# A change to a kernel

A Trainium2 kernel in Tile. Each change is traced through the code before it is run; then its result is given, and at the end why.

## The inputs

From the reference program:

~~~python
kernel_name = 'mk_adaln_ffn_d1_seqx_r4_f74301'
_drawn_inputs = setup_inputs
def setup_inputs(seed: int=0):
    np.random.seed(seed)
    _w = jnp.asarray
    def _rec_inputs():
        import jax
        import jax.numpy as jnp
        _rk = jax.random.key(seed)
        x = -1.394e-06 + 0.9999 * jax.random.normal(jax.random.fold_in(_rk, 1), (16, 256, 512), jnp.float32)
        _lenS = 256 - jax.random.randint(jax.random.fold_in(_rk, 7), (16,), 0, max(1, 256 // 4) + 1, jnp.int32)
        _lenS2 = 256 - jax.random.randint(jax.random.fold_in(_rk, 8), (16,), 0, max(1, 256 // 4) + 1, jnp.int32)
        cond_2048 = -0.00499425 + 1.0058 * jax.random.normal(jax.random.fold_in(_rk, 11), (16, 512), jnp.float32)
        return (x, cond_2048)
    x, cond_2048 = _rec_inputs()
    def _L0_cond_setup():
        import jax, jax.numpy as jnp
        import numpy as np
        B, T, D = (16, 128, 512)
        key = jax.random.key(seed)
        k0, k1, k2, k3 = jax.random.split(key, 4)
        scale = 1.0 / np.sqrt(D)
        return {'initial_state': jax.random.normal(k0, (B, D), jnp.float32), 'inputs': jax.random.normal(k1, (B, T, D), jnp.float32), 'W_ih': jax.random.normal(k2, (D, 3 * D), jnp.float32) * scale, 'W_hh': jax.random.normal(k3, (D, 3 * D), jnp.float32) * scale, 'b_ih': jnp.zeros((3 * D,), jnp.float32), 'b_hh': jnp.zeros((3 * D,), jnp.float32)}
    _L0_cond_all = _L0_cond_setup()
    _L0_cond_in = {k: v for k, v in _L0_cond_all.items() if k in ('W_ih', 'W_hh', 'b_ih', 'b_hh')}
    del _L0_cond_all
    def _L0_ffn_setup():
        import jax, jax.numpy as jnp
        import numpy as np
        IN_F, OUT_F = (512, 512)
        N_EXPERTS, RANK, TOP_K = (8, 128, 2)
        key = jax.random.key(seed)
        k_x, k_r, k_a, k_b = jax.random.split(key, 4)
        hidden_states = jax.random.normal(k_x, (4, 1024, IN_F), dtype=jnp.float32)
        router_w = jax.random.normal(k_r, (IN_F, N_EXPERTS), dtype=jnp.float32) * IN_F ** (-0.5)
        Wa = jax.random.normal(k_a, (N_EXPERTS, IN_F, RANK), dtype=jnp.float32) * IN_F ** (-0.5)
        Wb = jax.random.normal(k_b, (N_EXPERTS, RANK, OUT_F), dtype=jnp.float32) * RANK ** (-0.5)
        return {'hidden_states': hidden_states, 'router_w': router_w, 'Wa': Wa, 'Wb': Wb}
    _L0_ffn_all = _L0_ffn_setup()
    _L0_ffn_in = {k: v for k, v in _L0_ffn_all.items() if k in ('router_w', 'Wa', 'Wb')}
    del _L0_ffn_all
    return {'x': x, 'cond_2048': cond_2048, 'L0_cond_W_ih': _L0_cond_in['W_ih'], 'L0_cond_W_hh': _L0_cond_in['W_hh'], 'L0_cond_b_ih': _L0_cond_in['b_ih'], 'L0_cond_b_hh': _L0_cond_in['b_hh'], 'L0_ffn_router_w': _L0_ffn_in['router_w'], 'L0_ffn_Wa': _L0_ffn_in['Wa'], 'L0_ffn_Wb': _L0_ffn_in['Wb']}
def setup_inputs(seed=0):
    import zlib
    import numpy as np
    out = dict(_drawn_inputs(seed))
    spreads = {'L0_cond_b_ih': (0.0, 0.1), 'L0_cond_b_hh': (0.0, 0.1)}
    factors = {}
    for name, (base, spread) in spreads.items():
        noise = np.random.default_rng([zlib.crc32(name.encode()), seed]).standard_normal(out[name].shape)
        drawn = base * np.exp(spread * noise) if base else spread * noise
        out[name] = jnp.asarray(drawn.astype(out[name].dtype))
    for name, factor in factors.items():
        out[name] = (out[name] * factor).astype(out[name].dtype)
    return out
~~~

## The kernel

This version passes the check below. Parts that the changes do not touch are left out, as marked.

~~~python
from contextlib import ExitStack
import concourse.bass as bass
import concourse.tile as tile
from concourse import mybir
from concourse.masks import make_identity, make_upper_triangular
from concourse._compat import with_exitstack
FP = mybir.dt.float32
I32 = mybir.dt.int32
ORDER = mybir.DependencyInfo(
    mybir.DependencyClass.NoSync, mybir.DependencyReason.DATA
)
SYNC = mybir.DependencyInfo(
    mybir.DependencyClass.Sync, mybir.DependencyReason.DATA
)
AF = mybir.ActivationFunctionType
ALU = mybir.AluOpType
AX = mybir.AxisListType
PSUM = bass.MemoryType.PSUM
P = 128
TS = 8
CHUNKS = [7, 11, 7, 4]
LAG = 10
EARLY = list(range(82, 128, 4))
ROOM = {
    "ps": 3, "xg": 4, "wg": 4, "xt": 2, "at": 2, "yg": 2, "xr": 3, "a": 1, "aT": 1,
    "hc": 1, "load": 2, "copy": 1, "turn": 2, "early": 2,
}
def keep_order(tc):
    last = {}
    for ins in list(tc.nc.cur_bb.bb.instructions):
        if ins.engine in last:
            tc.add_manual_dep(ins, last[ins.engine], ORDER, reason="order")
        last[ins.engine] = ins.name
# ... lines 34 to 47 left out
):
    nc = tc.nc
    pe, dve, act, pool, sp = nc.tensor, nc.vector, nc.scalar, nc.gpsimd, nc.sync
    B, T, D = x.shape
    E, _, R = wa.shape
    NJ = D // P
    NQ = P // 32
    NB = T // TS
    NM = TS // 2
    G = 3 * D
    HE = E // 2
    const = ctx.enter_context(tc.tile_pool(name="const", bufs=1))
    xp = ctx.enter_context(tc.tile_pool(name="xp", bufs=2))
    xtp = ctx.enter_context(tc.tile_pool(name="xtp", bufs=3))
    stp = ctx.enter_context(tc.tile_pool(name="stp", bufs=3))
    rwp = ctx.enter_context(tc.tile_pool(name="rwp", bufs=2))
    chk = ctx.enter_context(tc.tile_pool(name="chk", bufs=2))
    slb = ctx.enter_context(tc.tile_pool(name="slb", bufs=4))
    dram = ctx.enter_context(
        tc.tile_pool(name="dram", bufs=2, space=bass.MemoryType.DRAM)
    )
    dramc = ctx.enter_context(
        tc.tile_pool(name="dramc", bufs=1, space=bass.MemoryType.DRAM)
    )
    moe = ctx.enter_context(tc.tile_pool(name="moe", bufs=2))
    ps_g = ctx.enter_context(tc.tile_pool(name="ps_g", bufs=1, space=PSUM))
    ps_b = ctx.enter_context(tc.tile_pool(name="ps_b", bufs=3, space=PSUM))
    ps_r = ctx.enter_context(tc.tile_pool(name="ps_r", bufs=1, space=PSUM))
    def big(name):
        return ps_b.tile([P, 512], FP, tag="big", name=name)
    xs = {}
    def load_x(i):
        xt = xp.tile([P, NM, P], FP, tag="x", name=f"x_{i}")
        for j in range(NJ):
            for s in range(2):
                p0 = 32 * j + 16 * s
                sp.dma_start(
                    xt[p0 : p0 + B],
                    x[:, i * TS + s : (i + 1) * TS : 2, j * P : (j + 1) * P],
                )
        xs[i] = xt
    load_x(0)
    h0 = const.tile([P, P], FP, name="h0")
    dve.memset(h0, 0.0)
    for j in range(NJ):
        act.dma_start(
            h0[32 * j + 16 : 32 * j + 32, :], cond[:, j * P : (j + 1) * P]
        )
    b_rows = {}
    for side, src in enumerate((b_ih, b_hh)):
        for g in (0, 2, 1):
            tag = ("xg", "wbg")[side]
            b_rows[side, g] = slb.tile([1, D], FP, tag=tag, name=f"b_{side}_{g}")
            act.dma_start(b_rows[side, g], src[None, g * D : (g + 1) * D])
    def load_w(name, src):
        w = const.tile([P, NQ, G], FP, name=name)
        for q in range(NQ):
            for j in range(NJ):
                d0 = j * P + q * 32
                sp.dma_start(w[32 * j : 32 * j + 32, q, :], src[d0 : d0 + 32, :])
        return w
    wih = load_w("wih", w_ih)
    whh = load_w("whh", w_hh)
    load_x(1)
    wr_sb = const.tile([P, NQ, E], FP, name="wr_sb")
    wa_sb = const.tile([P, NQ, E, R], FP, name="wa_sb")
    for j in range(NJ):
        sp.dma_start(
            wr_sb[32 * j : 32 * j + 32, :, :],
            router_w[j * P : (j + 1) * P, :].rearrange("(q c) e -> c q e", c=32),
        )
        for q in range(NQ):
# ... lines 120 to 124 left out
    wb_sb = const.tile([P, E, D], FP, name="wb_sb")
    sp.dma_start(wb_sb, wb.rearrange("e r f -> r e f"))
    zero = const.tile([P, 512], FP, name="zero")
    pool.memset(zero, 0.0)
    ones = const.tile([P, 1], FP, name="ones")
    pool.memset(ones, 1.0)
    half = const.tile([P, 1], FP, name="half")
    pool.memset(half, 0.5)
    ident = const.tile([P, P], FP, name="ident")
    make_identity(nc, ident)
    upper = const.tile([P, P], FP, name="upper")
    make_upper_triangular(nc, upper, val=1.0, diag=False)
    ones_sq = const.tile([P, P], FP, name="ones_sq")
    pool.memset(ones_sq, 1.0)
    KM = max(CHUNKS)
    SM = max((2 * P * k + (P - 1) * E) // P for k in CHUNKS)
    pages = const.tile([P, KM], FP, name="pages")
    for k in range(KM):
        pool.memset(pages[:, k : k + 1], float(P * k))
    count = const.tile([P, SM], FP, name="count")
    for k in range(SM):
        pool.memset(count[:, k : k + 1], float(k))
    before = const.tile([P, E, E], FP, name="before")
    pool.memset(before, 0.0)
    for e in range(1, E):
        pool.memset(before[:, e, 0:e], 1.0)
    x_slots = [
        dramc.tile([SM * P, D], FP, name=f"x_slots_{n}") for n in range(2)
# ... lines 153 to 157 left out
    def clear(n, k):
        ins = sp.dma_start(x_slots[n][k * P : (k + 1) * P, :], zero).ins
        x_users[n].append(ins.name)
    hists = []
    for n in range(3):
        hist = const.tile([P, TS, NQ, 48], FP, name=f"hist_{n}")
        pool.memset(hist, 0.0)
        hists.append(hist)
    rt = ps_r.tile([P, 512], FP, name="rt")
    pe.matmul(rt, lhsT=zero[:, 0:P], rhs=zero, start=True, stop=True)
    banks = []
    for n in range(2):
        pair = []
        for what in ("rn", "z"):
            g = ps_g.tile([P, 512], FP, name=f"{what}_{n}")
            for j in range(NJ):
                pe.matmul(
                    g[32 * j : 32 * j + 32, :], lhsT=zero[:, 0:32], rhs=zero,
                    start=True, stop=True,
                )
            pair.append(g)
        banks.append(pair)
    bias = const.tile([P, 4, P], FP, name="bias")
    bias_ps = big("bias_ps")
    for n, parts in enumerate((((0, 0), (1, 0)), ((1, 2),), ((0, 2),), ((0, 1), (1, 1)))):
        for k, (side, g) in enumerate(parts):
            for j in range(NJ):
                pe.matmul(
                    bias_ps[32 * j : 32 * j + 32, n * P : (n + 1) * P],
                    lhsT=ones_sq[0:1, 0:32],
                    rhs=b_rows[side, g][:, j * P : (j + 1) * P],
                    start=(k == 0), stop=(k == len(parts) - 1),
                )
    act.copy(bias.rearrange("p g d -> p (g d)"), bias_ps)
    xts = {}
    early = {}
    seeds = []
    def seed(m):
        if m < T // 2:
            src = early.pop(m) if m in EARLY else bias
            for n, b in enumerate((src[:, 0:3, :], src[:, 3:4, :])):
                b = b.rearrange("p g d -> p (g d)")
                ins = act.copy(banks[m % 2][n][:, 0 : b.shape[1]], b).ins
                if seeds:
                    tc.add_manual_dep(ins, seeds[-1].name, SYNC, reason="seen")
                seeds.append(ins)
    def trans_x(m):
        if m < T // 2 and m not in EARLY:
            xt = xtp.tile([P, NQ, 32], FP, tag="xT", name=f"xT_{m}")
            dve.transpose(
                xt.rearrange("p q c -> p (q c)"), xs[m // NM][:, m % NM, :]
            )
            xts[m] = xt
    def gate_in(m, q, seen=None):
        if m in EARLY:
            return
        w = wih[:, q, :].rearrange("p (g j d) -> p g j d", g=3, j=NJ)
        rn, zb = banks[m % 2]
        for j in range(NJ):
            pe.matmul(
                rn[32 * j : 32 * j + 32, 0 : 3 * P].rearrange(
                    "p (g d) -> p g d", g=3
                )[:, 0:3:2, :],
                lhsT=xts[m][:, q, :], rhs=w[:, 0:3:2, j, :],
                start=False, stop=(q == NQ - 1), skip_group_check=True,
            )
        for j in range(NJ):
            ins = pe.matmul(
                zb[32 * j : 32 * j + 32, 0:P],
                lhsT=xts[m][:, q, :], rhs=w[:, 1, j, :],
                start=False, stop=(q == NQ - 1), skip_group_check=True,
            ).ins
            if seen is not None and j == 0:
                tc.add_manual_dep(ins, seen.name, SYNC, reason="seen")
    def softmax(i, lg, nrm):
        rn = moe.tile([P, 1], FP, tag="rn", name=f"rn_{i}")
        dve.tensor_scalar_max(rn, nrm, 2e-12)
        dve.reciprocal(rn, rn)
        ls = moe.tile([P, E], FP, tag="ls", name=f"ls_{i}")
        dve.tensor_scalar_mul(ls, lg[:, 0:E], rn)
        mx = moe.tile([P, 1], FP, tag="mx", name=f"mx_{i}")
        dve.reduce_max(mx, ls, axis=AX.X)
        dve.tensor_scalar_mul(mx, mx, -1.0)
        ex = moe.tile([P, E], FP, tag="ex", name=f"ex_{i}")
        sm = moe.tile([P, 1], FP, tag="sm", name=f"sm_{i}")
        act.activation(ex, ls, AF.Exp, bias=mx, accum_out=sm)
        return ex, sm
    def top2(i, ex, sm, mask, cb):
        pr = moe.tile([P, 14], FP, tag="pr", name=f"pr_{i}")
        pool.memset(pr[:, E:14], 2.0)
        rs = moe.tile([P, 1], FP, tag="rs", name=f"rs_{i}")
        dve.reciprocal(rs, sm)
        dve.tensor_scalar_mul(pr[:, 0:E], ex, rs)
        m8 = moe.tile([P, 8], FP, tag="m8", name=f"m8_{i}")
        dve.max(m8, pr)
        rp = moe.tile([P, 14], FP, tag="rp", name=f"rp_{i}")
        dve.match_replace(rp, m8, pr, -1.0)
        s2 = moe.tile([P, 1], FP, tag="s2", name=f"s2_{i}")
# ... lines 256 to 259 left out
    class Piece:
        def __init__(self, gap=1, cost=0.0, pe=(), then=(), takes="", gives=""):
            self.gap, self.cost = gap, cost
            self.pe, self.then = list(pe), list(then)
            self.takes, self.gives = takes.split(), gives.split()
    def tokens(h, q, c):
        b0 = 16 + 4 * c
        return h[:, :, q, b0 : b0 + 4].rearrange("p t b -> p b t")
    def router(h):
        for q in range(NQ):
            for c in range(NJ):
                pe.matmul(
                    rt[32 * c : 32 * c + E, 0:32].rearrange("p (b t) -> p b t", t=TS),
                    lhsT=wr_sb[:, q, :], rhs=tokens(h, q, c),
                    start=(q == 0), stop=(q == NQ - 1),
                )
    class Early:
        def __init__(self, m):
            self.m = m
        def load(self):
            m = self.m
            self.x = slb.tile([P, D], FP, tag="yg1", bufs=2, name=f"xe_{m}")
            for j in range(NJ):
                for s in range(2):
                    p0 = 32 * j + 16 * s
                    sp.dma_start(
                        self.x[p0 : p0 + B, 0:P],
                        x[:, 2 * m + s, j * P : (j + 1) * P],
                    )
        def turn(self):
            self.xt = slb.tile([P, NQ, 32], FP, tag="at", bufs=2, name=f"xTe_{self.m}")
            dve.transpose(self.xt.rearrange("p q c -> p (q c)"), self.x[:, 0:P])
        def into(self, what, q):
            if what == "rn" and q == 0:
                self.ps = big(f"gi_{self.m}").rearrange("p (g d) -> p g d", g=4)
            w = wih[:, q, :].rearrange("p (g j d) -> p g j d", g=3, j=NJ)
            for j in range(NJ):
                g = self.ps[32 * j : 32 * j + 32]
                if what == "rn":
                    pe.matmul(
                        g[:, 0:3:2, :], lhsT=self.xt[:, q, :], rhs=w[:, 0:3:2, j, :],
                        start=(q == 0), stop=(q == NQ - 1),
                    )
                else:
                    pe.matmul(
                        g[:, 3, :], lhsT=self.xt[:, q, :], rhs=w[:, 1, j, :],
                        start=(q == 0), stop=(q == NQ - 1),
                    )
        def keep(self):
            gi = slb.tile([P, 4, P], FP, tag="yg0", bufs=2, name=f"ge_{self.m}")
            act.copy(gi[:, 0, :], self.ps[:, 0, :])
            act.copy(gi[:, 2:4, :], self.ps[:, 2:4, :])
            pool.tensor_copy(gi[:, 1, :], bias[:, 1, :])
            pool.tensor_add(gi[:, 0, :], gi[:, 0, :], bias[:, 0, :])
            pool.tensor_add(gi[:, 2:4, :], gi[:, 2:4, :], bias[:, 2:4, :])
            self.gi = gi
        def store(self):
            self.dram = dramc.tile([P, 4, P], FP, name=f"gd_{self.m}")
            sp.dma_start(self.dram, self.gi)
            at_step(2 * self.m - 16, self.back)
        def back(self):
            early[self.m] = moe.tile([P, 4, P], FP, tag="gl", name=f"gl_{self.m}")
            sp.dma_start(early[self.m], self.dram)
        def plan(self):
            pieces = [
                Piece(then=[("load",)], takes="early"),
                Piece(gap=2, then=[("turn",)], takes="at"),
            ] + [
                Piece(gap=0, cost=c, pe=[("into", what, q)])
                for what, c in (("rn", 0.43), ("z", 0.22))
                for q in range(NQ)
            ] + [Piece(then=[("store",)], gives="early")]
            pieces[2].gap, pieces[2].takes = 1, ["ps"]
            pieces[9].then, pieces[9].gives = [("keep",)], ["ps", "at"]
            return pieces
    class Chunk:
        def __init__(self, c, k):
            self.c, self.k = c, k
            self.n_slabs = (2 * P * k + (P - 1) * E) // P
            self.mask = chk.tile([P, KM + 1, E], FP, tag="mask", name=f"mask_{c}")
            self.pre = chk.tile([P, KM + 1, E], FP, tag="pre", name=f"pre_{c}")
            self.cb = chk.tile([P, KM, E], FP, tag="cb", name=f"cb_{c}")
            pool.memset(self.pre[:, 0, :], 0.0)
            pool.memset(self.mask[:, k, :], 0.0)
            self.x = x_slots[c % 2]
            self.y = dramc.tile([self.n_slabs * P, D], FP, name=f"y_slots_{c}")
            self.rows = []
            self.scatters, self.loads = [], []
        def ranks(self):
# ... lines 349 to 351 left out
            pe.matmul(
                ps[:, 0 : n + E], lhsT=ones_sq,
                rhs=self.pre[:, 0 : k + 1, :].rearrange("p k e -> p (k e)"),
                start=True, stop=False,
            )
            pe.matmul(
                ps[:, 0 : n + E], lhsT=upper,
                rhs=self.mask[:, 0 : k + 1, :].rearrange("p k e -> p (k e)"),
                start=False, stop=True,
            )
            self.rank = chk.tile([P, KM + 1, E], FP, tag="rank", name=f"rk_{c}")
# ... lines 363 to 366 left out
        def places(self):
            c, k, S = self.c, self.k, self.n_slabs
            full = chk.tile([P, E, KM], FP, tag="full", name=f"full_{c}")
            dve.tensor_tensor(
                full[:, :, 0:k],
                self.rank[:, k, :, None].broadcast_to([P, E, k]),
                pages[:, None, 0:k].broadcast_to([P, E, k]),
                ALU.is_gt,
            )
            t8 = chk.tile([P, E], FP, tag="t8", name=f"t8_{c}")
            dve.reduce_sum(t8, full[:, :, 0:k], axis=AX.X)
            self.t8 = t8
        def places2(self):
            c, k, t8 = self.c, self.k, self.t8
            tri = chk.tile([P, E, E], FP, tag="tri", name=f"tri_{c}")
# ... lines 382 to 384 left out
            first = chk.tile([P, E], FP, tag="first", name=f"first_{c}")
            dve.reduce_sum(first, tri, axis=AX.X)
            slot = chk.tile([P, KM, E], FP, tag="slot", name=f"slot_{c}")
# ... lines 388 to 396 left out
        def places3(self):
            c, k, sv = self.c, self.k, self.sv
            self.hi = chk.tile([P, KM], FP, tag="hi", name=f"hi_{c}")
            dve.reduce_max(self.hi[:, 0:k], sv, axis=AX.X)
            lo = chk.tile([P, KM], FP, tag="lo", name=f"lo_{c}")
# ... lines 402 to 404 left out
            for v, what in ((self.hi, "ihi"), (lo, "ilo")):
                ix = chk.tile([P, KM], I32, tag=what, bufs=3, name=f"{what}_{c}")
# ... lines 407 to 410 left out
        def experts(self):
            c, k, S = self.c, self.k, self.n_slabs
            end = chk.tile([P, E], FP, tag="end", name=f"end_{c}")
            dve.tensor_add(end, self.first, self.t8)
            past = chk.tile([P, SM, E - 1], FP, tag="past", name=f"past_{c}")
# ... lines 416 to 421 left out
            ef = chk.tile([P, SM], FP, tag="ef", name=f"ef_{c}")
            dve.reduce_sum(ef[:, 0:S], past[:, 0:S, :], axis=AX.X)
            self.expert = chk.tile([P, SM], I32, tag="expert", name=f"expert_{c}")
            dve.tensor_copy(self.expert[:, 0:S], ef[:, 0:S])
        def weights(self):
            c, k = self.c, self.k
            eq = chk.tile([P, KM, E], FP, tag="eq", name=f"eq_{c}")
# ... lines 429 to 433 left out
            whi = chk.tile([P, KM], FP, tag="whi", bufs=3, name=f"whi_{c}")
            dve.reduce_sum(whi[:, 0:k], eq[:, 0:k, :], axis=AX.X)
            wlo = chk.tile([P, KM], FP, tag="wlo", bufs=3, name=f"wlo_{c}")
# ... lines 437 to 439 left out
        def fetch(self, k):
            ht = moe.tile([P, D], FP, tag="ht2", bufs=2, name=f"ht2_{self.c}_{k}")
            sp.dma_start(ht, self.rows[k].rearrange("b t d -> (b t) d"))
            self.ht = getattr(self, "ht", {})
            self.ht[k] = ht
        def scatter(self, k):
            for ix in self.idx:
                ins = pool.indirect_dma_start(
                    out=self.x[:, :],
                    out_offset=bass.IndirectOffsetOnAxis(ap=ix[:, k : k + 1], axis=0),
# ... lines 450 to 458 left out
                for name in x_users[self.c % 2]:
                    tc.add_manual_dep(ins, name, SYNC, reason="slots")
                self.scatters.append(ins.name)
        def plan(self):
            k = self.k
            pieces = [
                Piece(gap=7, cost=0.9, pe=[("ranks",)],
                      then=[("places",), ("places2",)]),
                Piece(then=[("places3",)]),
                Piece(then=[("experts",)]),
                Piece(then=[("weights",)]),
            ] + [Piece() for _ in range(k - 2)]
            pieces[0].then[:0] = [("fetch", m) for m in range(2)]
            for m in range(k):
                pieces[2 + m].then.append(("scatter", m))
                if m + 2 < k:
                    pieces[2 + m].then.append(("fetch", m + 2))
            return pieces
    class Route:
        def __init__(self, i, hist, rows, chunk, k):
            self.i, self.hist, self.rows = i, hist, rows
            self.chunk, self.k = chunk, k
        def keep(self):
            hd = dram.tile([B, TS, D], FP, tag="H", bufs=14, name=f"H_{self.i}")
            for j in range(NJ):
                for s in range(2):
                    p0 = 32 * j + 16 * s
                    sp.dma_start(
                        hd[:, s:TS:2, j * P : (j + 1) * P],
                        self.rows[p0 : p0 + B, s:TS:2, :],
                    )
            self.chunk.rows.append(hd)
        def fetch(self):
            self.ht = moe.tile([P, D], FP, tag="ht", name=f"ht_{self.i}")
            sp.dma_start(
                self.ht, self.chunk.rows[self.k].rearrange("b t d -> (b t) d")
            )
        def logits(self):
            router(self.hist)
        def soft0(self):
            self.lg = moe.tile([P, 32], FP, tag="lgs", name=f"lg_{self.i}")
            dve.transpose(self.lg, rt[:, 0:32])
        def norm(self):
            i = self.i
            ss = moe.tile([P, 1], FP, tag="ss", name=f"ss_{i}")
            act.activation(self.ht, self.ht, AF.Square, accum_out=ss)
            self.nrm = moe.tile([P, 1], FP, tag="nrm", name=f"nrm_{i}")
            pool.tensor_tensor(self.nrm, ss, half, ALU.pow)
        def soft1(self):
            self.ex, self.sm = softmax(self.i, self.lg, self.nrm)
        def soft2(self):
            ch, k = self.chunk, self.k
            top2(self.i, self.ex, self.sm, ch.mask[:, k, :], ch.cb[:, k, :])
            pool.tensor_add(ch.pre[:, k + 1, :], ch.pre[:, k, :], ch.mask[:, k, :])
        def plan(self):
            return [
                Piece(then=[("keep",)]),
                Piece(cost=0.35, pe=[("logits",)], then=[("fetch",), ("soft0",)]),
                Piece(gap=2, then=[("norm",)]),
                Piece(then=[("soft1",)]),
                Piece(then=[("soft2",)]),
            ]
    class Slab:
        def __init__(self, chunk, n):
            self.chunk, self.n = chunk, n
            self.name = f"{chunk.c}_{n}"
        def load(self):
            n, ch = self.n, self.chunk
            self.xg = slb.tile([P, P // 32, P], FP, tag="xg", name=f"xg_{self.name}")
            for j in range(NJ):
                ins = sp.dma_start(
                    self.xg[32 * j : 32 * j + 32],
                    ch.x[n * P : (n + 1) * P, j * P : (j + 1) * P].rearrange(
                        "(g s) d -> s g d", s=32
                    ),
                ).ins
                for name in ch.scatters:
                    tc.add_manual_dep(ins, name, SYNC, reason="slots")
                ch.loads.append(ins.name)
            if n == ch.n_slabs - 1:
                x_users[ch.c % 2] = ch.loads
        def weights(self):
# ... lines 541 to 544 left out
            self.wa = slb.tile([P, NQ, R], FP, tag="wag", name=f"wag_{self.name}")
            self.wb = slb.tile([P, D], FP, tag="wbg", name=f"wbg_{self.name}")
# ... lines 547 to 553 left out
        def turn(self):
            self.xt = slb.tile([P, NQ, P], FP, tag="xgT", bufs=2, name=f"xgT_{self.name}")
            dve.transpose(
                self.xt.rearrange("p q (g s) -> p g q s", s=32),
                self.xg.rearrange("p g (q c) -> p g q c", c=32),
            )
        def down(self, n):
            if n == 0:
                self.ps = big(f"at_ps_{self.name}")
            for q in (2 * n, 2 * n + 1):
                for c in range(NJ):
                    c32 = slice(32 * c, 32 * c + 32)
                    pe.matmul(
                        self.ps[c32, 0:P], lhsT=self.wa[:, q, c32],
                        rhs=self.xt[:, q, :], start=(q == 0), stop=(q == NQ - 1),
                    )
        def mid(self):
            self.at = slb.tile([P, P], FP, tag="at", bufs=2, name=f"at_{self.name}")
            act.copy(self.at, self.ps[:, 0:P])
        def up(self, n):
            if n == 0:
                self.ps = big(f"y_ps_{self.name}")
            half = slice(n * (D // 2), (n + 1) * (D // 2))
            for c in range(NJ):
                c32 = slice(32 * c, 32 * c + 32)
                pe.matmul(
                    self.ps[c32, half], lhsT=self.at[:, c32], rhs=self.wb[:, half],
                    start=True, stop=True,
                )
        def store(self):
            n = self.n
            y = slb.tile([P, D], FP, tag="y", bufs=2, name=f"y_{self.name}")
            act.copy(y, self.ps)
            sp.dma_start(self.chunk.y[n * P : (n + 1) * P, :], y)
        def plan(self):
            return [
                Piece(then=[("load",)], takes="xg load", gives="load"),
                Piece(gap=2, then=[("weights",)], takes="wg copy", gives="copy"),
                Piece(gap=2, then=[("turn",)], takes="xt turn", gives="xg turn"),
                Piece(cost=0.43, pe=[("down", 0)], takes="ps"),
                Piece(gap=0, cost=0.43, pe=[("down", 1)], then=[("mid",)],
                      takes="at", gives="ps xt"),
                Piece(cost=0.43, pe=[("up", 0)], takes="ps"),
                Piece(gap=0, cost=0.43, pe=[("up", 1)], then=[("store",)],
                      gives="ps wg at"),
            ]
    class Combine:
        def __init__(self, i, chunk, k):
            self.i, self.chunk, self.k = i, chunk, k
        def load(self):
            i, ch = self.i, self.chunk
            self.xr = moe.tile([P, D], FP, tag="xr", bufs=3, name=f"xr_{i}")
            sp.dma_start(self.xr, x[:, i * TS : (i + 1) * TS, :])
            self.y = []
            for n, ix in enumerate(ch.idx):
                y = slb.tile([P, D], FP, tag=f"yg{n}", bufs=2, name=f"yg_{i}_{n}")
                pool.indirect_dma_start(
                    out=y[:, :],
                    out_offset=None,
                    in_=ch.y[:, :],
                    in_offset=bass.IndirectOffsetOnAxis(
                        ap=ix[:, self.k : self.k + 1], axis=0
                    ),
                    bounds_check=ch.n_slabs * P - 1,
                    oob_is_err=False,
                )
                self.y.append(y)
        def add(self, n):
            i, k, o = self.i, self.k, self.xr
            dve.scalar_tensor_tensor(
                o, self.y[n], self.chunk.w[n][:, k : k + 1], o, ALU.mult, ALU.add
            )
            if n:
                sp.dma_start(out[:, i * TS : (i + 1) * TS, :], o)
        def plan(self):
            return [
                Piece(then=[("load",)], takes="xr yg"),
                Piece(gap=3, then=[("add", 0)], takes="turn", gives="turn"),
                Piece(then=[("add", 1)], takes="turn", gives="turn xr yg"),
            ]
    class Moe:
        def __init__(self, i, hist):
            self.i, self.hist = i, hist
            self.ps = {}
        def prep(self):
            i = self.i
            self.hc = moe.tile([P, NQ, P], FP, tag="hc", bufs=1, name=f"hc_{i}")
            for q in range(NQ):
                pool.tensor_copy(
                    self.hc[:, q, :].rearrange("p (b t) -> p b t", t=TS),
                    self.hist[:, :, q, 16:32].rearrange("p t b -> p b t"),
                )
            self.sq = moe.tile([P, NQ, P], FP, tag="a", bufs=1, name=f"sq_{i}")
            pool.tensor_mul(self.sq, self.hc, self.hc)
        def load(self):
            i = self.i
            self.xr = moe.tile([P, D], FP, tag="xr", bufs=3, name=f"xr_{i}")
            sp.dma_start(self.xr, x[:, i * TS : (i + 1) * TS, :])
        def route(self):
            router(self.hist)
            for q in range(NQ):
                for c in range(NJ):
                    pe.matmul(
                        rt[32 * c : 32 * c + 1, 32:64],
                        lhsT=ones, rhs=self.sq[:, q, 32 * c : 32 * c + 32],
                        start=(q == 0), stop=(q == NQ - 1),
                    )
        def soft1(self):
            i = self.i
            self.lg = moe.tile([P, 2, 32], FP, tag="lg", name=f"lg_{i}")
            dve.transpose(self.lg.rearrange("p n e -> p (n e)"), rt[:, 0:64])
            self.nrm = moe.tile([P, 1], FP, tag="nrm", name=f"nrm_{i}")
            pool.tensor_tensor(self.nrm, self.lg[:, 1, 0:1], half, ALU.pow)
        def soft2(self):
            self.ex, self.sm = softmax(self.i, self.lg[:, 0, :], self.nrm)
        def soft3(self):
            i = self.i
            mask = moe.tile([P, E], FP, tag="mask", name=f"mask_b{i}")
            self.cb = moe.tile([P, E], FP, tag="cb", name=f"cb_b{i}")
            top2(i, self.ex, self.sm, mask, self.cb)
            self.a = moe.tile([P, E, R], FP, tag="a", bufs=1, name=f"a_{i}")
            self.aT = moe.tile([P, E, P], FP, tag="aT", bufs=1, name=f"aT_{i}")
        def down(self, s, q):
            if q == 0:
                self.ps["a", s] = big(f"a_ps_{self.i}_{s}")
            for c in range(NJ):
                c32 = slice(32 * c, 32 * c + 32)
                pe.matmul(
# ... lines 682 to 689 left out
        def scale(self, s):
            e4 = slice(s * HE, (s + 1) * HE)
            dve.tensor_mul(
                self.a[:, e4, :],
                self.ps.pop(("a", s)).rearrange("p (e r) -> p e r", e=HE),
                self.cb[:, e4, None].broadcast_to([P, HE, R]),
            )
        def trans(self, s):
            ps = big(f"aT_ps_{self.i}_{s}")
            for k in range(HE):
                pe.transpose(
                    ps[:, k * P : (k + 1) * P], self.a[:, s * HE + k, :], ident
                )
            self.ps["t", s] = ps
        def evict(self, s):
            act.copy(
                self.aT[:, s * HE : (s + 1) * HE, :].rearrange("p e t -> p (e t)"),
                self.ps.pop(("t", s)),
            )
        def up(self, e):
            if e == 0:
                self.ps["o"] = big(f"o_ps_{self.i}")
            for c in range(NJ):
                c32 = slice(32 * c, 32 * c + 32)
                pe.matmul(
                    self.ps["o"][c32, :],
                    lhsT=self.aT[:, e, c32],
                    rhs=wb_sb[:, e, :],
                    start=(e == 0),
                    stop=(e == E - 1),
                )
        def store(self):
            i = self.i
            dve.tensor_add(self.xr, self.ps.pop("o"), self.xr)
            sp.dma_start(out[:, i * TS : (i + 1) * TS, :], self.xr)
        def plan(self):
            pieces = [
                Piece(then=[("prep",)], takes="hc a"),
                Piece(cost=0.6, pe=[("route",)], then=[("soft1",)], gives="a"),
                Piece(cost=0.86, pe=[("down", 0, 0)], then=[("soft2",)], takes="ps"),
                Piece(cost=0.86, pe=[("down", 0, 1)], then=[("soft3",)], takes="a"),
                Piece(gap=0, cost=0.86, pe=[("down", 0, 2)]),
                Piece(gap=0, cost=0.86, pe=[("down", 0, 3)], then=[("scale", 0)],
                      gives="ps"),
            ] + [Piece(gap=0, cost=0.86, pe=[("down", 1, q)]) for q in range(NQ)] + [
                Piece(cost=0.6, pe=[("trans", 0)], then=[("evict", 0)],
                      takes="ps aT", gives="ps"),
                Piece(cost=0.6, pe=[("trans", 1)], then=[("evict", 1)],
                      takes="ps", gives="ps a hc"),
            ] + [Piece(gap=0, cost=0.86, pe=[("up", e)]) for e in range(E)]
            pieces[6].takes = ["ps"]
            pieces[9].then, pieces[9].gives = [("scale", 1)], ["ps"]
            pieces[12].gap, pieces[12].takes = 1, ["ps"]
            pieces[14].then, pieces[14].takes = [("load",)], ["xr"]
            pieces[19].then, pieces[19].gives = [("store",)], "ps aT xr".split()
            return pieces
    def h_in(hist, t):
        return hist[:, t, :, 0:32] if t % 2 == 0 else hist[:, t, :, 16:48]
    def step(i, t, hT, hrow, rows, first=None):
        rn, zb = banks[(i * NM + t // 2) % 2]
        def new(what, bufs=3):
            return stp.tile([P, P], FP, tag=what, bufs=bufs, name=f"{what}_{i}_{t}")
        def w(q, j):
            return whh[:, q, :].rearrange("p (g j d) -> p g j d", g=3, j=NJ)[:, :, j, :]
        def into_rn(q):
            for j in range(NJ):
                pe.matmul(
                    rn[32 * j : 32 * j + 32, 0 : 2 * P].rearrange(
                        "p (g d) -> p g d", g=2
                    ),
                    lhsT=hT[:, q, :], rhs=w(q, j)[:, 0:3:2, :],
                    start=False, stop=(q == NQ - 1), skip_group_check=True,
                )
        def into_z(q):
            for j in range(NJ):
                pe.matmul(
                    zb[32 * j : 32 * j + 32, 0:P],
                    lhsT=hT[:, q, :], rhs=w(q, j)[:, 1, :],
                    start=False, stop=(q == NQ - 1), skip_group_check=True,
                )
        if first is not None:
            for q in range(NQ):
                first(q)
                into_rn(q)
                into_z(q)
        else:
            for q in range(NQ):
                into_rn(q)
        r = new("r", 4)
        act.activation(r, rn[:, 0:P], AF.Tanh, scale=0.5)
        if first is None:
            for q in range(NQ):
                into_z(q)
        z = new("z", 4)
        seen = act.activation(z, zb[:, 0:P], AF.Tanh, scale=0.5).ins
        n = new("n")
        dve.scalar_tensor_tensor(n, r, 1.0, rn[:, P : 2 * P], ALU.add, ALU.mult)
        dve.scalar_tensor_tensor(n, n, 0.5, rn[:, 2 * P : 3 * P], ALU.mult, ALU.add)
        act.activation(n, n, AF.Tanh)
        zh = new("zh", 2)
        dve.scalar_tensor_tensor(zh, z, 1.0, hrow, ALU.add, ALU.mult)
        m = new("m", 2)
        dve.scalar_tensor_tensor(m, z, 1.0, n, ALU.subtract, ALU.mult)
        hn = rows[:, t, :]
        dve.scalar_tensor_tensor(hn, zh, 0.5, m, ALU.mult, ALU.subtract)
        hist = hists[i % 3]
        lo = 16 if t % 2 == 0 else 0
        dve.transpose(
            hist[:, t, :, lo : lo + 32], hn.rearrange("p (q c) -> p q c", q=NQ)
        )
        return h_in(hist, t), seen
    def back(hT, name):
        hrow = stp.tile([P, P], FP, tag="h", name=name)
        dve.transpose(hrow.rearrange("p (q c) -> p q c", q=NQ), hT)
        return hrow
    dve.tensor_scalar_mul(h0, h0, 2.0)
    h0T = const.tile([P, NQ, 48], FP, name="h0T")
    pool.memset(h0T, 0.0)
    dve.transpose(h0T[:, :, 0:32], h0.rearrange("p (q c) -> p q c", q=NQ))
    hT = h0T[:, :, 16:48]
    hrow = back(hT, "h_first")
    trans_x(0)
    trans_x(1)
    seed(0)
    seed(1)
    for m, q in [(0, q) for q in range(NQ)] + [(1, q) for q in range(NQ - 1)]:
        gate_in(m, q)
    def arrive(q):
        cut = 2 * D
        dve.tensor_scalar_mul(whh[:, q, 0:cut], whh[:, q, 0:cut], 0.5)
        act.mul(whh[:, q, cut:G], whh[:, q, cut:G], 0.5)
        if q:
            idle = big(f"idle_{q}")
            for _ in range(2):
                for j in range(NJ):
                    pe.matmul(
                        idle[32 * j : 32 * j + 32, :], lhsT=zero[:, 0:32], rhs=zero,
                        start=True, stop=True,
                    )
    agents = []
    starts = {}
    room = dict(ROOM)
    ends = [TS * sum(CHUNKS[: c + 1]) for c in range(len(CHUNKS))]
    ready = [e + LAG + k for e, k in zip(ends, CHUNKS)]
    n_slabs = [(2 * P * k + (P - 1) * E) // P for k in CHUNKS]
    def at_step(n, make):
        starts.setdefault(n, []).append(make)
    def begin(agent, rank, by=None):
        agent.place, agent.by = rank, by
        agent.todo = agent.plan()
        agent.since = now
        agents.append(agent)
        agents.sort(key=lambda a: a.place)
    chunks = []
    def slabs(c):
        ch = chunks[c]
        by = ready[c + 1] + 5 if c + 1 < len(CHUNKS) else T + 2
        ch.left = n_slabs[c]
        for n in range(n_slabs[c]):
            begin(Slab(ch, n), 1 + c, by)
    def combines(ch):
        k0 = ends[ch.c] // TS - ch.k
        for n in range(ch.k):
            at_step(
                now + 1 + n * (3 if now < T - TS else 1),
                lambda n=n: begin(Combine(k0 + n, ch, n), 8),
            )
    for c, k in enumerate(CHUNKS):
        at_step(ends[c] - k * TS, lambda c=c, k=k: chunks.append(Chunk(c, k)))
        at_step(ready[c], lambda c=c: slabs(c))
    at_step(2, lambda: [begin(Early(m), 20) for m in EARLY])
    for n in range(2):
        for k in range(n_slots[n]):
            at_step(6 + k + n * n_slots[0], lambda n=n, k=k: clear(n, k))
    credit = 0.0
    def choose(spare):
        nonlocal credit
        rates = {}
        for a in agents:
            if a.by is not None:
                rates[a.by] = rates.get(a.by, 0.0) + sum(p.cost for p in a.todo)
        credit += sum(r / max(1, by - now) for by, r in rates.items())
        credit = min(credit, 1.3) if now <= T else 3.5
        spent = 0.0
        picked = []
        stuck = set()
        for a in agents:
            gap = now - a.since
            while a.todo and a.todo[0].gap <= gap:
                p = a.todo[0]
                key = (a.place, len(a.todo)) if a.place else None
                if key in stuck or any(room[x] < 1 for x in p.takes):
                    break
                if p.cost and a.by is not None:
                    if spent + p.cost > spare and credit < 0.5 * p.cost:
                        break
                    credit -= p.cost
                if isinstance(a, Early) and spent + p.cost > spare:
                    break
                spent += p.cost
                for x in p.takes:
                    room[x] -= 1
                picked.append((a, p))
                a.todo.pop(0)
                a.since = now
                gap = 0
            if a.todo and a.place:
                stuck.add((a.place, len(a.todo)))
        return picked
    def advance(phase, picked):
        for a, p in picked:
            for what, *args in (p.then if phase else p.pe):
                getattr(a, what)(*args)
            if phase:
                for x in p.gives:
                    room[x] += 1
        if phase:
            for a in [a for a in agents if not a.todo]:
                agents.remove(a)
                if isinstance(a, Slab):
                    a.chunk.left -= 1
                    if not a.chunk.left:
                        combines(a.chunk)
    def new_rows(i):
        rows = rwp.tile([P, TS, P], FP, tag="rows", name=f"rows_{i}")
        dve.memset(rows[0:1, 0, 0:1], 0.0)
        return rows
    n_sparse = sum(CHUNKS)
    now = 0
    rows_next = new_rows(0)
    for i in range(NB):
        rows, rows_next = rows_next, None
        for t in range(TS):
            for make in starts.pop(now, []):
                make()
            now += 1
            m = i * NM + t // 2
            hT, seen = step(i, t, hT, hrow, rows, arrive if now == 1 else None)
            if m == 0:
                if t == 0:
                    gate_in(1, NQ - 1, seen)
            elif m + 1 < T // 2:
                q = 0 if t % 2 == 0 else 2
                gate_in(m + 1, q)
                gate_in(m + 1, q + 1, seen)
            picked = choose(1.8 if m + 1 in EARLY else 0.5)
            advance(0, picked)
            hrow = back(hT, f"h_{i}_{t}")
            advance(1, picked)
            if t % 2 == 0:
                trans_x(m + 2)
            else:
                seed(m + 2)
            if t == 3 and i + 2 < NB:
                load_x(i + 2)
            if t == TS - 2:
                rows_next = new_rows(i + 1)
        if i < n_sparse:
            ch = chunks[-1]
            k = i - (ends[ch.c] // TS - ch.k)
            begin(Route(i, hists[i % 3], rows, ch, k), 0)
            if k == ch.k - 1:
                begin(ch, 0)
        else:
            begin(Moe(i, hists[i % 3]), 10 + i, T + 4)
    while agents or starts:
        for make in starts.pop(now, []):
            make()
        now += 1
        picked = choose(0.0)
        advance(0, picked)
        advance(1, picked)
    keep_order(tc)
_INS = [
# ... lines 964 to 973 left out
_OUTS = [((16, 256, 512), "float32")]
def kernel(**inputs):
# ... lines 976 to 982 left out
    for name in _INS:
        a = _np.ascontiguousarray(inputs[name])
        arrays[f"in_{name}_dram"] = a
        args.append(
            nc.dram_tensor(
# ... lines 988 to 990 left out
    for i, (shape, dtype) in enumerate(_OUTS):
        dt = _mybir.dt.from_np(_np.dtype(dtype))
        args.append(nc.dram_tensor(f"out_{i}_dram", shape, dt, kind="ExternalOutput").ap())
# ... lines 994 to 996 left out
    got = tuple(r.results[0][f"out_{i}_dram"] for i in range(len(_OUTS)))
    return got[0]
~~~

## The check

Each version is built for the chip and then run in the instruction-level simulator with its race detector on. The run must end, and the outputs must be finite and agree with the reference within bounds. A version can fail by a data race, a semaphore race, a deadlock, NaN or inf, wrong values, a read of memory that it has not written, or a refusal by the build. The simulator fills memory that was never written with NaN and refuses most reads of bytes that still belong to an earlier tile. Tile gives a tile its slot at its first write; tiles of one tag take their slots in the order in which the code first writes them, while other ready work may be reordered; a deadlock over slots is found when the kernel is built.

## Change 1, to the kernel above

~~~diff
--- before.py
+++ after.py
@@ -20,7 +20,8 @@
 TS = 8
 CHUNKS = [7, 11, 7, 4]
 LAG = 10
-EARLY = list(range(82, 128, 4))
+EARLY = [84, 85, 86, 87] + list(range(91, 128, 4))
+HEAD = [2, 3]
 ROOM = {
     "ps": 3, "xg": 4, "wg": 4, "xt": 2, "at": 2, "yg": 2, "xr": 3, "a": 1, "aT": 1,
     "hc": 1, "load": 2, "copy": 1, "turn": 2, "early": 2,
@@ -76,8 +77,8 @@
     def big(name):
         return ps_b.tile([P, 512], FP, tag="big", name=name)
     xs = {}
-    def load_x(i):
-        xt = xp.tile([P, NM, P], FP, tag="x", name=f"x_{i}")
+    def load_x(i, pool=xp, tag="x"):
+        xt = pool.tile([P, NM, P], FP, tag=tag, name=f"x_{i}")
         for j in range(NJ):
             for s in range(2):
                 p0 = 32 * j + 16 * s
@@ -107,6 +108,7 @@
                 sp.dma_start(w[32 * j : 32 * j + 32, q, :], src[d0 : d0 + 32, :])
         return w
     wih = load_w("wih", w_ih)
+    load_x(EARLY[0] // NM, slb, "xg")
     whh = load_w("whh", w_hh)
     load_x(1)
     wr_sb = const.tile([P, NQ, E], FP, name="wr_sb")
@@ -194,7 +196,7 @@
     seeds = []
     def seed(m):
         if m < T // 2:
-            src = early.pop(m) if m in EARLY else bias
+            src = early.pop(m) if m in EARLY + HEAD else bias
             for n, b in enumerate((src[:, 0:3, :], src[:, 3:4, :])):
                 b = b.rearrange("p g d -> p (g d)")
                 ins = act.copy(banks[m % 2][n][:, 0 : b.shape[1]], b).ins
@@ -202,14 +204,14 @@
                     tc.add_manual_dep(ins, seeds[-1].name, SYNC, reason="seen")
                 seeds.append(ins)
     def trans_x(m):
-        if m < T // 2 and m not in EARLY:
+        if m < T // 2 and m not in EARLY + HEAD:
             xt = xtp.tile([P, NQ, 32], FP, tag="xT", name=f"xT_{m}")
             dve.transpose(
                 xt.rearrange("p q c -> p (q c)"), xs[m // NM][:, m % NM, :]
             )
             xts[m] = xt
     def gate_in(m, q, seen=None):
-        if m in EARLY:
+        if m in EARLY + HEAD:
             return
         w = wih[:, q, :].rearrange("p (g j d) -> p g j d", g=3, j=NJ)
         rn, zb = banks[m % 2]
@@ -278,6 +280,8 @@
             self.m = m
         def load(self):
             m = self.m
+            if m in EARLY[:4]:
+                return
             self.x = slb.tile([P, D], FP, tag="yg1", bufs=2, name=f"xe_{m}")
             for j in range(NJ):
                 for s in range(2):
@@ -287,8 +291,13 @@
                         x[:, 2 * m + s, j * P : (j + 1) * P],
                     )
         def turn(self):
-            self.xt = slb.tile([P, NQ, 32], FP, tag="at", bufs=2, name=f"xTe_{self.m}")
-            dve.transpose(self.xt.rearrange("p q c -> p (q c)"), self.x[:, 0:P])
+            m = self.m
+            self.xt = slb.tile([P, NQ, 32], FP, tag="at", bufs=2, name=f"xTe_{m}")
+            if m in HEAD + EARLY[:4]:
+                rows = xs[m // NM][:, m % NM, :]
+            else:
+                rows = self.x[:, 0:P]
+            dve.transpose(self.xt.rearrange("p q c -> p (q c)"), rows)
         def into(self, what, q):
             if what == "rn" and q == 0:
                 self.ps = big(f"gi_{self.m}").rearrange("p (g d) -> p g d", g=4)
@@ -306,17 +315,20 @@
                         start=(q == 0), stop=(q == NQ - 1),
                     )
         def keep(self):
-            gi = slb.tile([P, 4, P], FP, tag="yg0", bufs=2, name=f"ge_{self.m}")
+            tag, bufs = ("xg", 4) if self.m in HEAD else ("yg0", 2)
+            gi = slb.tile([P, 4, P], FP, tag=tag, bufs=bufs, name=f"ge_{self.m}")
             act.copy(gi[:, 0, :], self.ps[:, 0, :])
             act.copy(gi[:, 2:4, :], self.ps[:, 2:4, :])
             pool.tensor_copy(gi[:, 1, :], bias[:, 1, :])
             pool.tensor_add(gi[:, 0, :], gi[:, 0, :], bias[:, 0, :])
             pool.tensor_add(gi[:, 2:4, :], gi[:, 2:4, :], bias[:, 2:4, :])
             self.gi = gi
+            if self.m in HEAD:
+                early[self.m] = gi
         def store(self):
             self.dram = dramc.tile([P, 4, P], FP, name=f"gd_{self.m}")
             sp.dma_start(self.dram, self.gi)
-            at_step(2 * self.m - 16, self.back)
+            at_step(2 * self.m - 6, self.back)
         def back(self):
             early[self.m] = moe.tile([P, 4, P], FP, tag="gl", name=f"gl_{self.m}")
             sp.dma_start(early[self.m], self.dram)
@@ -331,6 +343,7 @@
             ] + [Piece(then=[("store",)], gives="early")]
             pieces[2].gap, pieces[2].takes = 1, ["ps"]
             pieces[9].then, pieces[9].gives = [("keep",)], ["ps", "at"]
+            pieces[1].gap = 0 if self.m in EARLY[:4] else 3
             return pieces
     class Chunk:
         def __init__(self, c, k):
@@ -812,20 +825,27 @@
     trans_x(1)
     seed(0)
     seed(1)
-    for m, q in [(0, q) for q in range(NQ)] + [(1, q) for q in range(NQ - 1)]:
-        gate_in(m, q)
+    for m in (0, 1):
+        for q in range(NQ):
+            gate_in(m, q)
+    head = [Early(m) for m in HEAD]
+    for agent in head:
+        agent.turn()
+    for what in ("rn", "z"):
+        for q in range(NQ):
+            head[0].into(what, q)
+    head[0].keep()
     def arrive(q):
         cut = 2 * D
         dve.tensor_scalar_mul(whh[:, q, 0:cut], whh[:, q, 0:cut], 0.5)
         act.mul(whh[:, q, cut:G], whh[:, q, cut:G], 0.5)
-        if q:
-            idle = big(f"idle_{q}")
-            for _ in range(2):
-                for j in range(NJ):
-                    pe.matmul(
-                        idle[32 * j : 32 * j + 32, :], lhsT=zero[:, 0:32], rhs=zero,
-                        start=True, stop=True,
-                    )
+        if q == 1:
+            for n in range(NQ):
+                head[1].into("rn", n)
+        elif q == 2:
+            for n in range(NQ):
+                head[1].into("z", n)
+            head[1].keep()
     agents = []
     starts = {}
     room = dict(ROOM)
@@ -857,7 +877,7 @@
     for c, k in enumerate(CHUNKS):
         at_step(ends[c] - k * TS, lambda c=c, k=k: chunks.append(Chunk(c, k)))
         at_step(ready[c], lambda c=c: slabs(c))
-    at_step(2, lambda: [begin(Early(m), 20) for m in EARLY])
+    at_step(0, lambda: [begin(Early(m), 20) for m in EARLY])
     for n in range(2):
         for k in range(n_slots[n]):
             at_step(6 + k + n * n_slots[0], lambda n=n, k=k: clear(n, k))
@@ -925,14 +945,11 @@
             now += 1
             m = i * NM + t // 2
             hT, seen = step(i, t, hT, hrow, rows, arrive if now == 1 else None)
-            if m == 0:
-                if t == 0:
-                    gate_in(1, NQ - 1, seen)
-            elif m + 1 < T // 2:
+            if 0 < m and m + 1 < T // 2:
                 q = 0 if t % 2 == 0 else 2
                 gate_in(m + 1, q)
                 gate_in(m + 1, q + 1, seen)
-            picked = choose(1.8 if m + 1 in EARLY else 0.5)
+            picked = choose(1.8 if m == 0 or m + 1 in EARLY + HEAD else 0.5)
             advance(0, picked)
             hrow = back(hT, f"h_{i}_{t}")
             advance(1, picked)
@@ -940,7 +957,7 @@
                 trans_x(m + 2)
             else:
                 seed(m + 2)
-            if t == 3 and i + 2 < NB:
+            if t == 3 and i + 2 < NB and i + 2 not in xs:
                 load_x(i + 2)
             if t == TS - 2:
                 rows_next = new_rows(i + 1)
~~~

### Trace

1. The hunks, in order.
   - `EARLY` goes from 12 entries (82..126 by 4) to 14 (84..87, then 91..127 by 4); `HEAD = [2, 3]` is new.
   - `load_x` gains `pool, tag`. `load_x(EARLY[0] // NM, slb, "xg")` fills `xs[21]` from slb tag "xg" (4 slots).
   - `seed`, `trans_x` and `gate_in` treat `HEAD` like `EARLY`.
   - `Early.load` returns at once for 84..87. `turn` reads `xs` for those and for `HEAD`.
   - `keep` puts `HEAD` tiles in tag "xg" and fills `early`. `back` runs at `2*m - 6` instead of `2*m - 16`. The turn gap is 0 or 3.
   - `gate_in(1, 3)` moves ahead of the loop. Heads 2 and 3 are computed in the prologue and in `arrive`, where the `idle` matmuls go away.
   - Earlies begin at step 0. Spare is 1.8 for m = 0 and for `HEAD`. `load_x` skips a block already in `xs`.

2. `load_x`: the parameter `pool` hides the GpSimd handle only inside that function, whose other calls are `sp.dma_start`. The shape `[P, NM, P]` is 2048 bytes per partition, the same as a slab's `xg`. Block 21 holds times 168..175, so m = 84..87 sit at `[:, m % NM, :]` = 0..3, with times 2m and 2m+1 in the two 16-row halves. `i + 2 not in xs` skips only block 21, whose m values never reach the body of `trans_x`. The data are right.

3. Can the "xg" slots block? First writes in code order are: three `b_0_*` rows, x_21, ge_2, ge_3, then slabs. The `b_0_*` rows are last read by the bias matmuls, before ge_2 is written. ge_2 is read by `seed(2)` at loop index 1 and ge_3 by `seed(3)` at index 3. x_21 is read by four turns, so those must come before slabs, which begin at `ready[0]` = 56+10+7 = 73.

   Schedule (`now` values): 84 and 85 load and turn at 1; 84's matmuls run at 2 and 3; 85's at 3 and 4. 86 turns at 5, 87 at 6. x_21 is free after 6, and slab loads start at 74. All four slots are free by then.

4. Heads. `turn` takes both "at" slots for xTe_2 and xTe_3, and `xs[0]` is still block 0. `load_x(2)` comes at index 3, after these reads. gi_2 and gi_3 follow bias_ps in the three `big` slots. `into` finishes "rn" over q = 0..3 before "z" starts in the same bank, so the second `start` clears bits of a closed group and leaves its data, as the Trainium skill's PSUM page describes. Column block 1 is never written, and `keep` reads blocks 0 and 2:4 only, taking block 1 from `bias`.

   Head 3: `arrive(1)` issues "rn", `arrive(2)` issues "z" and `keep`, so `early[3]` exists during step 0. `early[2]` exists before the loop. Neither pop can miss.

5. `gate_in` and seeds. `gate_in(1, 0..3)` all follow `seed(1)` in code. In the loop, m = 1 and 2 call `gate_in(2)` and `gate_in(3)`, which return; m = 3 calls `gate_in(4)`, whose `xts[4]` was made at index 4 and whose seed came at index 5. Bits in `banks` were set over whole banks by the initial zero matmuls, so the `start=False` matmuls of `step` add onto the seed. Block 2, which receives no matmul for `HEAD`, already holds the input part. The removed `seen` dependency orders accesses that Tile tracks anyway. The `idle` matmuls produced nothing that was read.

6. `back` against `seed`. The write of gl_m is at index 2m-6; `seed(m)` is at index 2(m-2)+1 = 2m-3. For 84..87: writes at 162, 164, 166, 168; reads at 165, 167, 169, 171. gl has two slots. gl_86 at the start of index 166 follows the read of gl_84 at 165, and gl_87 at 168 follows 167. For 91, the write is at 176. Two slots are enough.

7. Does every Early store before its `back` step? If not, `early.pop` fails. After 87 (matmuls at 9, 11..15), spare is 0.5: four steps for "rn", two for "z", with a step lost to each `logits` (10, 18, 26, ...) and one to `ranks` at 63. Then 91 uses 16..22, 95 uses 23..29, 99 30..36, 103 37..43, 107 44..49, 111 51..56, 115 57..64, 119 65..71, 123 72..78. Slabs reach `down` at 79, taking 0.43 of 0.5 in nearly every step, so 127 is left: loaded at 73, turned at 76, waiting. It needs its store by 248. Spare is 1.8 again for m+1 = 84..87, at `now` 167..174, and chunk 1's slabs reach `down` only near 171. It finishes near 170, well before 248. The earliest deadline, 162 for m = 84, was met at 4.

8. Does the waiting Early 127 block slots? xTe_127 holds one "at" slot, and `room["at"]` counts it, so slabs run with one. Slots come from a free pool, so the next at tile takes the slab's freed slot and need not wait for xTe_127. A slab's `up` 1 gives the room back before the next `mid`, so progress continues. xe_127 was released at its turn at 76.

9. Could ge_127 meet Combine in "yg0"? Both use its two slots under separate rooms ("early", "yg"). Chunk 0 has (1792+1016)//128 = 21 slabs, 84 cost pieces, so it ends near 165, and its Combines then load every third step. A Combine's y0 is read by `add(0)` with gap 3; the next Combine loads in that same step, but the earlier agent's `add` comes first in code. Normally one Combine y0 is live, and ge_127 has the second slot until its store one step later.

   The danger is an `add` delayed by room "turn" exactly when 127 reaches `keep`: then the ACT copy would wait on a DVE add behind later tanh results. "turn" is 2, is returned within the same step, and slab turns are one or so per step, so a delay is unlikely. The exact step is not counted out here; none of the unprinted bodies carries a room. This remains a small open risk.

10. Space: no new tag and no larger tile in SBUF or PSUM; only more DRAM `gd_` tiles. Operands: `dve.transpose` reads SBUF rows of 128 columns; `keep`'s GpSimd operations touch only SBUF `gi` and `bias`. `down`, `ranks`, `places2`, `places3`, `experts`, `weights`, `top2`, `scatter` and `kernel` are partly unprinted and not changed.

11. Weighing: no certain fault was found. The riskiest new access is x_21 in the shared "xg" slots; it closes with `pieces[1].gap = 0 if self.m in EARLY[:4] else 3`, which puts all four reads by step 6, before the slabs at 74. A slot deadlock between ge_127 and the Combines is the leftover possibility. The forecast is that the version passes.

Verdict before the run: it passes the check (chance of passing: 82 in 100).

### Result

The version passed the check.

## Why change 1 passed

A near version deadlocked:

~~~text
DeadlockException: Deadlock detected!
Tile gl_86_13862 (needed by I-13863, InstDMACopy from kernel.py::334) is waiting for a slot of tag 'gl' of pool 'moe' (bufs=2); all of that tag's slots are held by gl_84_13467, gl_85_13694.
If the tiles on a line above must be live at the same time, raise bufs= for their tag or give some of them another tag.
  line 1011, in kernel: with _tile.TileContext(nc) as tc:
~~~

From that version to this one:

~~~diff
--- before.py
+++ after.py
@@ -329,5 +329,5 @@
             self.dram = dramc.tile([P, 4, P], FP, name=f"gd_{self.m}")
             sp.dma_start(self.dram, self.gi)
-            at_step(2 * self.m - 16, self.back)
+            at_step(2 * self.m - 6, self.back)
         def back(self):
             early[self.m] = moe.tile([P, 4, P], FP, tag="gl", name=f"gl_{self.m}")
~~~

The tight place is tag `gl` of pool `moe`, two slots. `EARLY` now holds four consecutive entries, 84 to 87, and each `gl` tile lives from `back` until `seed(m)` at index 2m-3.

With `at_step(2 * self.m - 6, self.back)` the writes fall at 162, 164, 166, 168 and the reads at 165, 167, 169, 171, so two tiles live at once are enough.

With `- 16` the writes of `gl_84`, `gl_85`, `gl_86` fall at 152, 154, 156, while `seed(84)` stays at 165. The message shows that state: `gl_86` waits, and `gl_84` and `gl_85` hold both slots.

A long wait becomes a cycle because `keep_order` fixes the order on each engine. One likely closing path: `Route` 19 issues `fetch` of `ht_19` on the sync queue at `now` 162, behind the blocked `gl_86` copy; `norm` on ScalarE needs `ht_19` at 164; `seed(84)` follows on ScalarE at 166. The message names the tiles, not this path.

The passing kernel had `- 16` too; spacing of four entries, eight steps, against a life of 13 steps kept at most two tiles live.

On a chip. No chip run of this version is shown, and a pass in the simulator leaves that open.

The trace in hindsight. The forecast was right, and step 6 decided it: its write and read indices recount correctly, though it does not say that a third live tile closes a cycle. Step 5, "orders accesses that Tile tracks anyway", is false: `seen` reads the z bank of `banks[0]`, while `gate_in(1, ...)` writes `banks[1]`, so the removed edge joined two different tiles. Steps 7 and 9 lean on estimates: `Early` 127 near 170 and the `Combine` timing. The pass settles the open doubt over `ge_127` in "yg0" for the build; the missing fault stays missing in this version.

To carry over. When prefetches into a tag become more closely spaced, list each tile's first write and last read by step and compare the most live at once with `bufs`. If there are too many, look for a later transfer on the same ordered queue that the releasing read depends on.
